# A change to a kernel

A Trainium2 kernel in Tile for eight cores. Each change is traced through the code before it is run; then its result is given, and at the end why.

## The inputs

From the reference program:

~~~python
kernel_name = 'mk_adj_resnorm_d1_adj_r2_ab6410'
_drawn_inputs = setup_float32
def setup_float32(seed: int=0):
    np.random.seed(seed)
    _w = jnp.asarray
    def _rec_inputs():
        import jax
        import jax.numpy as jnp
        _gk = jax.random.key(0)
        x = 7.22e-05 + 1 * jax.random.normal(jax.random.fold_in(_gk, 1), (8, 2048, 128), jnp.float32)
        _a = jax.random.bernoulli(jax.random.fold_in(_gk, 2), 0.0078125, (2048, 2048))
        _a = jnp.logical_or(_a, jnp.swapaxes(_a, -1, -2))
        _a = jnp.logical_or(_a, jnp.eye(2048, dtype=bool))
        _af = _a.astype(jnp.float32)
        _af = _af * jax.random.uniform(jax.random.fold_in(_gk, 3), (2048, 2048), jnp.float32, 0.05, 0.119748)
        adj = _af
        return (x, adj)
    x, adj = _rec_inputs()
    def _L0_gnn_setup():
        import jax, jax.numpy as jnp
        import numpy as np
        B, N, F_IN, F_OUT = (8, 2048, 128, 128)
        key = jax.random.key(0)
        k1, k2, k3 = jax.random.split(key, 3)
        H = jax.random.normal(k1, (B, N, F_IN), dtype=jnp.float32)
        W = jax.random.normal(k2, (F_IN, F_OUT), dtype=jnp.float32) * (1.0 / np.sqrt(F_IN))
        A = jax.random.normal(k3, (N, N), dtype=jnp.float32) * (1.414 * np.sqrt(2.0 / (N + N)))
        return {'H': H, 'W': W, 'A': A}
    _L0_gnn_all = _L0_gnn_setup()
    _L0_gnn_in = {k: v for k, v in _L0_gnn_all.items() if k in ('W',)}
    del _L0_gnn_all
    return {'x': x, 'adj': adj, 'L0_gnn_W': _L0_gnn_in['W']}
def setup_float32(seed=0):
    import zlib
    import numpy as np
    out = dict(_drawn_inputs(seed))
    spreads = {}
    factors = {}
    for name, (base, spread) in spreads.items():
        noise = np.random.default_rng([zlib.crc32(name.encode()), seed]).standard_normal(out[name].shape)
        drawn = base * np.exp(spread * noise) if base else spread * noise
        out[name] = jnp.asarray(drawn.astype(out[name].dtype))
    for name, factor in factors.items():
        out[name] = (out[name] * factor).astype(out[name].dtype)
    return out
def setup_inputs():
    return {k: jnp.asarray(v).astype(jnp.bfloat16) for k, v in setup_float32(0).items()}
~~~

## The kernel

This version passes the check below.

~~~python
import concourse.bass as bass
from concourse import mybir
from concourse.libnrt import PhysicalAddress
from concourse.masks import make_identity
from concourse.replica_groups import get_dma_mask_from_physical, logical_to_physical_core_id
BF = mybir.dt.bfloat16
F32 = mybir.dt.float32
ALU = mybir.AluOpType
ACTF = mybir.ActivationFunctionType
AXX = mybir.AxisListType.X
ENG = mybir.EngineType
XORDER = [0, 7, 1, 6, 2, 5, 4, 3]
HALVED = [7, 6, 5, 4, 3]
ORDERED = {ENG.PE, ENG.Activation, ENG.DVE, ENG.Pool}
B, N, F = 8, 2048, 128
R = 8
ROWS = N // R
EPS = 1e-5
TINY = 1.5e-35
def input_shard_spec():
    return {}
def kernel(tc, ins, outs):
    nc = tc.nc
    x, adj, w = ins["x"], ins["adj"], ins["L0_gnn_W"]
    out = outs[0]
    pid_v = nc.vector.partition_id()
    with (
        tc.sbuf_pool(name="const", bufs=1) as const,
        tc.sbuf_pool(name="work", bufs=3) as work,
        tc.psum_pool(name="psum", bufs=5) as psum,
        tc.psum_pool(name="psumz", bufs=2) as psumz,
        tc.psum_pool(name="psum1", bufs=1) as psum1,
    ):
        with tc.manual_schedule(engines=ORDERED):
            arow = [None] + [const.tile([128, 2, 256], BF, name=f"arow{d}") for d in range(1, 5)]
            acol = [const.tile([128, 2, 256], BF, name=f"acol{d}") for d in range(5)]
            srx = {d: const.tile([128, 2, 256], BF, name=f"srx{d}") for d in range(5, 8)}
            xb = {
                b: const.tile([128, 8, 256], BF, name=f"xb{b}") for b in XORDER
            }
            w_sb = const.tile([128, 128], BF, name="w_sb")
            mine = const.tile([128, 5, 2], F32, name="mine")
            def x_pieces(b, k):
                cuts = {0, 8, 8 - k if k else 4}
                if b == 0:
                    cuts |= {4, 6} | ({2} if k == 4 or k == 0 else set()) if k >= 4 or k == 0 else {2, 4}
                if b in (7, 6, 5):
                    cuts |= {3} if k in (0, 1, 2, 3, 4) else {6 if k == 5 else 4}
                cuts = sorted(cuts)
                return [(lo, hi, (k + lo) % 8) for lo, hi in zip(cuts[:-1], cuts[1:])]
            def x_load(b, k, lo, hi, j):
                xv = x[b].rearrange("(j p t) f -> p j (t f)", t=2, p=128)
                nc.sync.dma_start(out=xb[b][:, lo:hi, :], in_=xv[:, j : j + hi - lo, :])
            ident = const.tile([128, 128], BF, name="ident")
            make_identity(nc, ident[:])
            for arm in tc.SwitchCoreId([ENG.SP, ENG.Pool], n=128):
                k = arm.logical % 8
                own = slice(k * ROWS, (k + 1) * ROWS)
                def load_row(d):
                    j = (k + d) % 8
                    nc.sync.dma_start(
                        out=arow[d][:],
                        in_=adj[own, j * ROWS : (j + 1) * ROWS].rearrange("(h q) m -> q h m", h=2),
                    )
                def load_col(d, eng):
                    j = (k + d) % 8
                    eng.dma_start(
                        out=acol[d][:],
                        in_=adj[j * ROWS : (j + 1) * ROWS, own].rearrange("(p t) n -> p t n", t=2),
                    )
                for d in (2, 3, 4):
                    load_col(d, nc.gpsimd)
                load_col(0, nc.sync)
                load_row(1)
                load_col(1, nc.sync)
                for d in (2, 3, 4):
                    load_row(d)
                for piece in x_pieces(0, k)[:2]:
                    x_load(0, k, *piece)
            yall = {b: const.tile([128, R, 2, 128], BF, name=f"yall{b}") for b in range(B) if b not in HALVED}
            yrecv = {(b, h): const.tile([64, R, 256], BF, name=f"yrecv{b}{h}") for b in HALVED for h in range(2)}
            dext = const.tile([128, 16, 5, 2], F32, name="dext")
            with tc.collective(
                replica_groups=[list(range(8))], shared_outs=[dext[:]] + [t[:] for t in srx.values()] + [t[:] for t in [*yall.values(), *yrecv.values()]],
                sems=5 + 13
            ) as cc:
                dsem, *ysem = cc.sems
                rsem = {d: ysem.pop() for d in (5, 6, 7)}
                lsem = ysem.pop()
                wz = const.tile([128, 512], BF, name="wz")
                nc.vector.memset(wz[:], 0.0)
                ident32 = const.tile([128, 128], F32, name="ident32")
                nc.vector.tensor_copy(ident32[:], ident[:])
                ones = const.tile([128, 1], BF, name="ones")
                nc.vector.memset(ones[:], 1.0)
                warm = const.tile([128, 1], F32, name="warm")
                nc.vector.memset(warm[:], 1.0)
                nc.scalar.activation(warm[:], warm[:], ACTF.Sqrt)
                dyn = const.tile([128, 8], F32, name="dyn")
                nc.vector.memset(dyn[:, bass.ds(pid_v, 1)], 1.0)
                zwarm = psumz.tile([128, 512], F32, name="z")
                for _ in range(5):
                    nc.tensor.matmul(zwarm[:], lhsT=wz[:, 0:128], rhs=wz[:], start=True, stop=True)
                sraw = [const.tile([128, 2, 256], BF, name=f"sraw{d}") for d in range(5)]
                dps = psum1.tile([128, 2], F32, name="dps")
                def s_tile(dst, d, t, first=True):
                    for s in range(2):
                        if d == 0:
                            blk, o = acol[0][:, s, :], dst.rearrange("p (q s) -> p s q", s=2)[:, s, :]
                        else:
                            blk, o = arow[d][:, s, :], dst[:, s * 128 : (s + 1) * 128]
                        nc.tensor.matmul(
                            o,
                            lhsT=blk.rearrange("q (p t) -> q t p", t=2)[:, t, :],
                            rhs=ident[:],
                            start=(first and s == 0),
                            stop=False,
                            skip_group_check=True,
                        )
                    nc.tensor.matmul(
                        dst,
                        lhsT=ident[:],
                        rhs=acol[d][:, t, :],
                        start=False,
                        stop=True,
                        skip_group_check=True,
                    )
                def relu(d, t, sps):
                    part = mine[:, 4 - d, t : t + 1] if d else None
                    if t == (d == 4):
                        nc.scalar.activation(sraw[d][:, t, :], sps, ACTF.Relu, accum_out=part)
                    elif part is None:
                        nc.vector.tensor_scalar(sraw[d][:, t, :], sps, 0.0, None, op0=ALU.max)
                    else:
                        nc.vector.tensor_scalar(sraw[d][:, t, :], sps, 0.0, 0.0, op0=ALU.max, op1=ALU.add, accum_out=part)
                def row_sums(d, t):
                    for s in range(2):
                        nc.tensor.matmul(
                            dps[:, s : s + 1],
                            lhsT=sraw[d][:, t, :].rearrange("p (q s) -> p s q", s=2)[:, s, :],
                            rhs=ones[:],
                            start=(d == 0 and t == 0 and s == 0),
                            stop=(d == 3 and t == 1),
                            skip_group_check=True,
                        )
                def send_blocks():
                    for arm in tc.SwitchCoreId([ENG.Pool], n=128):
                        rank = arm.logical % 8
                        base = arm.logical - rank
                        phys = [logical_to_physical_core_id(base + r, arm.node_id_4) for r in range(8)]
                        for e in (1, 2, 3):
                            to = phys[(rank + e) % 8]
                            dst = PhysicalAddress.from_phys(to, node_id=arm.node_id_4)
                            cc.remote_dma(
                                srx[8 - e][:].rearrange("p t n -> p (t n)"),
                                sraw[e][:].rearrange("p t n -> p (t n)"),
                                remote_sem=rsem[8 - e],
                                local_sem=lsem,
                                pid=dst.pnc,
                                routing_id=dst.rid,
                                dma_engine_mask=get_dma_mask_from_physical(phys[rank], to),
                            )
                todo = []
                for d, t in [(d, t) for d in range(5) for t in range(2)]:
                    sps = psum.tile([128, 512], F32, name="ps")
                    s_tile(sps[:, 0:256], d, t)
                    relu(d, t, sps[:, 0:256])
                    if d < 4:
                        todo.append((d, t))
                    if (d, t) == (1, 1):
                        nc.vector.tensor_copy(xb[0][:, 7, 0:2], sraw[1][:, 1, 0:2])
                    if (d, t) == (3, 1):
                        nc.vector.tensor_copy(xb[0][:, 4, 0:2], sraw[2][:, 1, 0:2])
                        send_blocks()
                    if len(todo) > 3:
                        row_sums(*todo.pop(0))
                while todo:
                    row_sums(*todo.pop(0))
                nc.vector.tensor_scalar(mine[:, 4, :], dps[:, 0:2], TINY, None, op0=ALU.max)
                inc = sum(
                    cc.remote_dma_broadcast_einops(
                        dext[:, c : c + 8].rearrange("p r e s -> p r (e s)"),
                        mine[:].rearrange("p e s -> p (e s)"),
                        remote_sem=dsem,
                        repeat="R p f -> S p R f",
                    )
                    for c in (0, 8)
                )
                for arm in tc.SwitchCoreId([ENG.SP], n=128):
                    k = arm.logical % 8
                    for piece in x_pieces(0, k)[:1:-1]:
                        x_load(0, k, *piece)
                    for piece in x_pieces(7, k):
                        x_load(7, k, *piece)
                    nc.sync.dma_start(out=w_sb[:], in_=w[:, :])
                    for piece in x_pieces(XORDER[2], k):
                        x_load(XORDER[2], k, *piece)
                    for b in XORDER[3:7]:
                        for piece in x_pieces(b, k):
                            x_load(b, k, *piece)
                late_s = {}
                for arm in tc.SwitchCoreId([ENG.Pool], n=128):
                    rank = arm.logical % 8
                    base = arm.logical - rank
                    phys = [logical_to_physical_core_id(base + r, arm.node_id_4) for r in range(8)]
                    for e in (1, 2, 3):
                        mask = get_dma_mask_from_physical(phys[(rank - e) % 8], phys[rank])
                        cc.wait_inc(rsem[8 - e], bin(mask).count("1"), acquire=[srx[8 - e][:]])
                    masks = [get_dma_mask_from_physical(phys[rank], phys[(rank + e) % 8]) for e in (1, 2, 3)]
                    cc.wait_inc(
                        lsem, sum(bin(v).count("1") for v in masks), acquire_for_writing=[sraw[e][:] for e in (1, 2, 3)]
                    )
                spair = [psum.tile([128, 512], F32, name="ps") for _ in range(3)]
                def late_tiles(d):
                    for t in range(2):
                        late_s[d, t] = spair[d - 5][:, t * 256 : (t + 1) * 256]
                        for s in range(2):
                            nc.tensor.matmul(
                                late_s[d, t].rearrange("p (q s) -> p s q", s=2)[:, s, :],
                                lhsT=srx[d][:, s, :].rearrange("q (p t) -> q t p", t=2)[:, t, :],
                                rhs=ident[:],
                                start=(t == 0 and s == 0),
                                stop=(t == 1 and s == 1),
                                skip_group_check=True,
                            )
                late_tiles(7)
                late_tiles(6)
                for _ in range(2):
                    nc.tensor.matmul(zwarm[:], lhsT=wz[:, 0:128], rhs=wz[:], start=True, stop=True)
                cc.wait_inc(dsem, inc, acquire=[dext[:]])
                dall = const.tile([128, 8, 2], F32, name="dall")
                win = dext[:].rearrange("p i e s -> p (i e s)")[:, 40:160]
                gath = bass.AP(win.tensor, win.offset, [list(win.ap[0]), [10, 8], [1, 2], [12, 5]])
                nc.vector.tensor_reduce(dall[:], gath, axis=AXX, op=ALU.add)
                dflat = dall[:].rearrange("p d s -> p (d s)")
                crot = const.tile([128, 16], F32, name="crot")
                dsq = const.tile([128, 2, 16], F32, name="dsq")
                nc.scalar.activation(
                    dsq[:], bass.AP(dflat.tensor, dflat.offset, [list(dflat.ap[0]), [0, 2], [1, 16]]), ACTF.Sqrt
                )
                def inverse(lo, hi):
                    src = dsq[:].rearrange("p c d -> p (c d)")[:, bass.ds(pid_v * 2 + lo, hi - lo)]
                    nc.vector.reciprocal(crot[:, lo:hi], src)
                sp = [const.tile([128, 2, 256], BF, name=f"sp{d}") for d in range(8)]
                epsdh = const.tile([128, 2], F32, name="epsdh")
                dinv = const.tile([128, 2], F32, name="dinv")
                ndinv = const.tile([128, 2], F32, name="ndinv")
                dsafe = const.tile([128, 2], F32, name="dsafe")
                epsd = const.tile([128, 2], F32, name="epsd")
                down = dflat[:, bass.ds(pid_v * 2, 2)]
                nc.vector.scalar_tensor_tensor(dsafe[:], down, TINY, down, op0=ALU.is_le, op1=ALU.add)
                inverse(2, 4)
                inverse(4, 16)
                for _ in range(2):
                    nc.tensor.matmul(zwarm[:, 0:16], lhsT=ident32[:], rhs=dflat, start=True, stop=True)
                late_tiles(5)
                wneg = const.tile([128, 128], BF, name="wneg")
                ORDER = [(d % 8, t) for d in range(1, 9) for t in range(2)]
                class Unit:
                    def __init__(self, b, half=None):
                        self.b, self.half, self.full = b, half, half is None
                        self.split = half == 0 and b in (7, 6, 5)
                        self.n = 2 if self.full else 1
                        self.pool, self.tag = (work, "") if self.full else (const, f"{b}{half}")
                        self.lo, self.hi = (0, 128) if self.full else (half * 64, half * 64 + 64)
                    def scaled_x(self, on_pool=False):
                        self.xd = self.pool.tile([128, self.n, 128], F32, name=f"xd{self.tag}")
                        for s in range(2):
                            o = self.xd[:, s, :] if self.full else self.xd[s * 64 : (s + 1) * 64, 0, :]
                            xo = xb[self.b][self.lo : self.hi, 0, s * 128 : (s + 1) * 128]
                            c = dinv[self.lo : self.hi, s : s + 1]
                            if on_pool:
                                nc.gpsimd.tensor_scalar(o, xo, c, None, op0=ALU.mult)
                            else:
                                nc.scalar.activation(o, xo, ACTF.Copy, scale=c)
                    def start(self):
                        self.z = (psumz if self.full else psum).tile([128, 512], F32, name="z" if self.full else "ps")
                    def main(self, order):
                        for d, t in order:
                            nc.tensor.matmul(
                                self.z[:, 0 : 128 * self.n],
                                lhsT=xb[self.b][:, d, t * 128 : (t + 1) * 128],
                                rhs=sp[d][:, t, 2 * self.lo : 2 * self.hi],
                                start=((d, t) == ORDER[0]),
                                stop=((d, t) == ORDER[-1]),
                            )
                    def copy_z(self):
                        self.zt = self.pool.tile([128, 128 * self.n], BF, name=f"zt{self.tag}")
                        nc.scalar.copy(
                            self.zt[:].rearrange("f (s q) -> f q s", s=2),
                            self.z[:, 0 : 128 * self.n].rearrange("f (q s) -> f q s", s=2),
                        )
                    def project(self):
                        self.ops = psum.tile([128, 512], F32, name="ps")
                        for s in range(self.n):
                            nc.tensor.matmul(
                                self.ops[:, s * 128 : (s + 1) * 128],
                                lhsT=self.zt[:, s * 128 : (s + 1) * 128],
                                rhs=wneg[:],
                                start=(s == 0),
                                stop=True,
                                skip_group_check=True,
                            )
                    def residual(self):
                        self.h = self.pool.tile([128, self.n, 128], BF, name=f"h{self.tag}")
                        nc.vector.scalar_tensor_tensor(
                            self.h[:].rearrange("p s o -> p (s o)"),
                            self.ops[:, 0 : 128 * self.n],
                            0.0,
                            self.xd[:].rearrange("p s o -> p (s o)"),
                            op0=ALU.max,
                            op1=ALU.add,
                        )
                    def stats(self, between=lambda: None):
                        st = self.pool.tile([128, 2, 6], F32, name=f"st{self.tag}")
                        self.mv = self.pool.tile([128, 2, 2], F32, name=f"mv{self.tag}")
                        for s in range(self.n):
                            nc.vector.bn_stats(st[:, s, :], self.h[:, s, :])
                        between()
                        for s in range(self.n):
                            nc.vector.bn_aggr(self.mv[:, s, :], st[:, s, :])
                    def deviation(self):
                        self.rstd = self.pool.tile([128, 2], F32, name=f"rstd{self.tag}")
                        eps = epsd[:] if self.full else epsdh[:, self.half : self.half + 1]
                        for s in range(self.n):
                            nc.scalar.activation(
                                self.rstd[:, s : s + 1], self.mv[:, s, 1:2], ACTF.Sqrt, bias=eps[:, s : s + 1]
                            )
                    def reciprocal(self):
                        nc.vector.reciprocal(self.rstd[:, 0 : self.n], self.rstd[:, 0 : self.n])
                    def normalise(self, s=0):
                        rows, c = slice(0, 128), s
                        if self.full:
                            o = yall[self.b][:, 0, s, :]
                        elif self.split:
                            rows, c = slice(s * 64, (s + 1) * 64), 0
                            o = yrecv[self.b, self.half][:, 0, s * 128 : (s + 1) * 128]
                        else:
                            self.y = const.tile([128, 128], BF, name=f"y{self.tag}")
                            o = self.y[:]
                        nc.vector.tensor_scalar(
                            o,
                            self.h[rows, c, :],
                            self.mv[rows, c, 0:1],
                            self.rstd[rows, c : c + 1],
                            op0=ALU.subtract,
                            op1=ALU.mult,
                        )
                    def keep_own(self):
                        for s in range(2):
                            nc.scalar.copy(
                                yrecv[self.b, self.half][:, 0, s * 128 : (s + 1) * 128],
                                self.y[s * 64 : (s + 1) * 64, :],
                            )
                full = [Unit(b) for b in XORDER if b not in HALVED]
                early = [Unit(7, 0), Unit(6, 0), Unit(5, 0), Unit(4, 0), Unit(4, 1)]
                late = [Unit(3, 0), Unit(3, 1), Unit(5, 1), Unit(6, 1), Unit(7, 1)]
                on_act = {(2, 1), (4, 0), (5, 0), (5, 1), (7, 0), (7, 1)}
                for d, t in ORDER:
                    c = crot[:, 2 * d + t : 2 * d + t + 1]
                    if d >= 5:
                        if (d, t) in on_act:
                            nc.scalar.activation(sp[d][:, t, :], late_s[d, t], ACTF.Copy, scale=c)
                        else:
                            nc.vector.tensor_scalar(sp[d][:, t, :], late_s[d, t], c, None, op0=ALU.mult)
                    elif d == 0:
                        nc.gpsimd.tensor_scalar(sp[d][:, t, :], sraw[d][:, t, :], c, None, op0=ALU.mult)
                    elif (d, t) in on_act:
                        nc.scalar.activation(sp[d][:, t, :], sraw[d][:, t, :], ACTF.Copy, scale=c)
                    else:
                        nc.vector.tensor_scalar(sp[d][:, t, :], sraw[d][:, t, :], c, None, op0=ALU.mult)
                    if (d, t) == (2, 0):
                        inverse(0, 2)
                    if (d, t) == (4, 1):
                        nc.scalar.activation(dinv[:], dsafe[:], ACTF.Sqrt)
                    if (d, t) == (6, 1):
                        nc.vector.tensor_scalar(ndinv[:], dinv[:], -1.0, None, op0=ALU.mult)
                    if d == 0:
                        dg = sp[0][:, t, :].rearrange("p (q s) -> p s q", s=2)[:, t, :]
                        nc.vector.scalar_tensor_tensor(dg, ident[:], ndinv[:, t : t + 1], dg, op0=ALU.mult, op1=ALU.add)
                nc.vector.tensor_scalar(epsd[:], dsafe[:], EPS, None, op0=ALU.mult)
                nc.scalar.mul(wneg[:], w_sb[:], -1.0)
                units = [u for pair in zip(full[:3], early[:3]) for u in pair] + early[3:] + late
                def pair_main(f, h, head, mid):
                    f.start()
                    h.start()
                    f.main(ORDER[:head])
                    mid()
                    f.main(ORDER[head:LAG])
                    for j, step in enumerate(ORDER):
                        h.main([step])
                        f.main(ORDER[j + LAG : j + LAG + 1])
                LAG = 6
                def chain(f, h, then=lambda: None):
                    f.residual()
                    h.residual()
                    f.stats()
                    h.stats()
                    f.deviation()
                    h.deviation()
                    f.reciprocal()
                    f.normalise(0)
                    f.normalise(1)
                    then()
                    h.reciprocal()
                    h.normalise(0)
                    h.normalise(1)
                def hold_last_x():
                    nc.vector.tensor_copy(xb[XORDER[-1]][:, 0, 0:2], sraw[0][:, 0, 0:2])
                    for arm in tc.SwitchCoreId([ENG.SP], n=128):
                        for piece in x_pieces(XORDER[-1], arm.logical % 8):
                            x_load(XORDER[-1], arm.logical % 8, *piece)
                f0, f1, f2 = full
                h0, h1, h2, h3, h4 = early
                l0, l1, l2, l3, l4 = late
                f0.scaled_x()
                for u in (h0, l4, l3):
                    u.scaled_x(on_pool=True)
                pair_main(f0, h0, 5, lambda: None)
                for half in range(2):
                    for s in range(2):
                        nc.vector.tensor_copy(
                            epsdh[s * 64 : (s + 1) * 64, half : half + 1], epsd[half * 64 : (half + 1) * 64, s : s + 1]
                        )
                f0.copy_z()
                h0.copy_z()
                f1.scaled_x()
                h1.scaled_x()
                pair_main(f1, h1, 5, lambda: (f0.project(), h0.project()))
                chain(f0, h0, hold_last_x)
                f1.copy_z()
                h1.copy_z()
                f2.scaled_x()
                pair_main(f2, h2, 5, lambda: (f1.project(), h1.project()))
                h2.scaled_x()
                l2.scaled_x()
                chain(f1, h1)
                h3.scaled_x()
                f2.copy_z()
                h2.copy_z()
                h4.scaled_x()
                h3.start()
                h3.main(ORDER[:8])
                f2.project()
                h3.main(ORDER[8:12])
                h2.project()
                h3.main(ORDER[12:])
                h3.copy_z()
                l0.scaled_x()
                h4.start()
                h4.main(ORDER[:8])
                h3.project()
                h4.main(ORDER[8:])
                f2.residual()
                h2.residual()
                f2.stats()
                h2.stats()
                f2.deviation()
                h4.copy_z()
                h2.deviation()
                l1.scaled_x()
                h3.residual()
                f2.reciprocal()
                f2.normalise(0)
                f2.normalise(1)
                h2.reciprocal()
                h3.stats(lambda: h2.normalise(0))
                def half_main(u, prev):
                    u.start()
                    u.main(ORDER[:8])
                    prev.project()
                    u.main(ORDER[8:])
                def chain_half(u, prev, fill):
                    u.residual()
                    fill()
                    u.stats(prev.reciprocal)
                half_main(l0, h4)
                l0.copy_z()
                h3.deviation()
                chain_half(h4, h3, lambda: h2.normalise(1))
                half_main(l1, l0)
                l1.copy_z()
                h4.deviation()
                chain_half(l0, h4, h3.normalise)
                l0.deviation()
                half_main(l2, l1)
                l2.copy_z()
                h3.keep_own()
                chain_half(l1, l0, h4.normalise)
                l1.deviation()
                half_main(l3, l2)
                l3.copy_z()
                h4.keep_own()
                chain_half(l2, l1, l0.normalise)
                l2.deviation()
                l0.keep_own()
                half_main(l4, l3)
                l4.copy_z()
                l4.project()
                chain_half(l3, l2, l1.normalise)
                l3.deviation()
                l1.keep_own()
                l2.normalise()
                l2.keep_own()
                l4.residual()
                l3.reciprocal()
                l4.stats()
                l4.deviation()
                l3.normalise()
                l3.keep_own()
                l4.reciprocal()
                l4.normalise()
                l4.keep_own()
                outv = out.rearrange("b (r q s) o -> b q r (s o)", r=R, s=2)
                outh = out.rearrange("b (r h q s) o -> b h q r (s o)", r=R, h=2, s=2)
                for arm in tc.SwitchCoreId([ENG.Pool, ENG.SP], n=128):
                    rank = arm.logical % 8
                    base = arm.logical - rank
                    phys = [logical_to_physical_core_id(base + k, arm.node_id_4) for k in range(8)]
                    if rank == 0:
                        cc.wait_entry_barrier(synchronizes=[])
                        total = sum(bin(get_dma_mask_from_physical(phys[k], phys[0])).count("1") for k in range(1, 8))
                        for u, sem in zip(units, ysem):
                            if u.full:
                                cc.wait_inc(sem, total, acquire=[yall[u.b][:]])
                                nc.sync.dma_start(out=outv[u.b], in_=yall[u.b][:].rearrange("q r s o -> q r (s o)"))
                            else:
                                recv = yrecv[u.b, u.half]
                                cc.wait_inc(sem, total if u.split else 2 * total, acquire=[recv[:]])
                                nc.sync.dma_start(out=outh[u.b, u.half], in_=recv[:])
                    else:
                        root = PhysicalAddress.from_phys(phys[0], node_id=arm.node_id_4)
                        for u, sem in zip(units, ysem):
                            if u.full:
                                pieces = [(yall[u.b][:, rank], yall[u.b][:, 0])]
                                pieces = [tuple(v.rearrange("q s o -> q (s o)") for v in pieces[0])]
                            elif u.split:
                                pieces = [(yrecv[u.b, u.half][:, rank], yrecv[u.b, u.half][:, 0])]
                            else:
                                pieces = [
                                    (
                                        yrecv[u.b, u.half][:, rank, s * 128 : (s + 1) * 128],
                                        u.y[s * 64 : (s + 1) * 64, :],
                                    )
                                    for s in range(2)
                                ]
                            for dst, src in pieces:
                                cc.remote_dma(
                                    dst,
                                    src,
                                    remote_sem=sem,
                                    pid=root.pnc,
                                    routing_id=root.rid,
                                    dma_engine_mask=get_dma_mask_from_physical(phys[rank], phys[0]),
                                )
~~~

## The check

Each version is built for the chip and then run in the instruction-level simulator with its race detector on. The run must end, and the outputs must be finite and agree with the reference within bounds. A version can fail by a data race, a semaphore race, a deadlock, NaN or inf, wrong values, a read of memory that it has not written, or a refusal by the build. The simulator fills memory that was never written with NaN and refuses most reads of bytes that still belong to an earlier tile. Tile gives a tile its slot at its first write; tiles of one tag take their slots in the order in which the code first writes them, while other ready work may be reordered; a deadlock over slots is found when the kernel is built.

## Change 1, to the kernel above

~~~diff
--- before.py
+++ after.py
@@ -182,6 +182,7 @@
                         dext[:, c : c + 8].rearrange("p r e s -> p r (e s)"),
                         mine[:].rearrange("p e s -> p (e s)"),
                         remote_sem=dsem,
+                        local_sem=lsem,
                         repeat="R p f -> S p R f",
                     )
                     for c in (0, 8)
@@ -207,9 +208,8 @@
                         mask = get_dma_mask_from_physical(phys[(rank - e) % 8], phys[rank])
                         cc.wait_inc(rsem[8 - e], bin(mask).count("1"), acquire=[srx[8 - e][:]])
                     masks = [get_dma_mask_from_physical(phys[rank], phys[(rank + e) % 8]) for e in (1, 2, 3)]
-                    cc.wait_inc(
-                        lsem, sum(bin(v).count("1") for v in masks), acquire_for_writing=[sraw[e][:] for e in (1, 2, 3)]
-                    )
+                    done = 2 * nc.gpsimd.remote_dma_broadcast_local_sem_inc + sum(bin(v).count("1") for v in masks)
+                    cc.wait_inc(lsem, done, acquire_for_writing=[mine[:]] + [sraw[e][:] for e in (1, 2, 3)])
                 spair = [psum.tile([128, 512], F32, name="ps") for _ in range(3)]
                 def late_tiles(d):
                     for t in range(2):
~~~

### Trace

1. Hunk one adds `local_sem=lsem` to the call inside the `for c in (0, 8)` generator, so both broadcasts now also increment `lsem`. Their source is `mine`, their destinations are the two halves of `dext`, and `dsem` is unchanged. Hunk two replaces the count waited for on `lsem` with `done = 2 * nc.gpsimd.remote_dma_broadcast_local_sem_inc + sum(...)` and adds `mine[:]` to `acquire_for_writing`. No tile, pool tag, PSUM bank or shape changes.

2. Semaphore stock. `sems=5 + 13` gives 18. `dsem, *ysem` leaves 17, the three `rsem` pops leave 14, and `lsem = ysem.pop()` leaves 13. Units number 3 full, 5 early and 5 late, so `zip(units, ysem)` pairs 13 with 13. `lsem` is therefore never used as an output semaphore, and the new increments cannot reach a later `wait_inc(sem, total)`.

3. Who increments `lsem`? First, `send_blocks()` at (d, t) = (3, 1): for e = 1, 2, 3, `local_sem=lsem`. The old wait counts these as the bits of `get_dma_mask_from_physical(phys[rank], phys[(rank + e) % 8])`, the same mask each send uses. Second, the broadcasts for c = 0 and c = 8. A search of the rest finds no other `lsem`: the final `cc.remote_dma` calls pass only `remote_sem=sem`.

4. Can the wait be met by the wrong increments? The Trainium skill's page on DMA warns that two DMAs sharing one semaphore make an intermediate value ambiguous, since one transfer's engine increments can fill another's count. Here there is a single wait on `lsem`, placed after all five issues. If its value is the sum of everything the five add, the ambiguity disappears: only completion of all five reaches it. For rank 0 that is m1 + m2 + m3 + 2L, with m the mask bit counts and L the broadcast constant. Rank 7 has the same form with destinations 0, 1, 2. No wait on a partial value remains. Had hunk one been made without the larger total, the broadcasts could have stood in for block sends; the enlarged `done` closes that.

5. Is 2L the right count? The generator makes exactly two calls, c = 0 and c = 8. Each maps `"R p f -> S p R f"` with a view `dext[:, c : c + 8]` of 8 ranks by 10 values, from `mine` of 10 values per partition. The factor 2 agrees if a call issues one broadcast. The body of the einops helper and the value of the constant are not printed, and the Trainium skill does not say either. The name describes the local increment of one broadcast, and it is read from the Pool engine, where this kernel's remote sends are issued. This count stays the open point: a value too high would hang Pool, a value too low would leave an ambiguous wait.

6. Could Pool stall for ever on the longer wait? The broadcasts need `mine`: slots 0 to 3 are written by the `relu` accumulations for d = 4 down to 1, and slot 4 by `nc.vector.tensor_scalar(mine[:, 4, :], dps[:, 0:2], ...)`. These use ACT, DVE and PE work that precedes this Pool block in program order. None of it needs `srx` or `dext`, which are the first data Pool's waits release. Every core issues its three sends and two broadcasts before it waits on `rsem` or `lsem`, so no ring of cores forms. Local completion of a broadcast does not require the peers to execute their `dsem` wait.

7. What does `acquire_for_writing=[mine[:]]` touch? `mine` is a `const` tile with bufs=1 and its own name. After the broadcasts no line writes or reads it, and the statistics come from `dext`. The acquisition matches the source of the two transfers, as `sraw[1..3]` matches the block sends. It orders nothing against another engine that could wait in return.

8. Neighbours on Pool. Before the block stand the broadcast issues; after it come the `sp[0]` scalings and `scaled_x(on_pool=True)`. They begin later if the broadcasts complete late, which costs time only. `cc.wait_inc(dsem, inc, acquire=[dext[:]])` keeps its count, since `inc` sums the calls' return values, and `remote_sem=dsem` is unaltered. `done` is computed inside the arm from that arm's `masks`, so each core has its own number.

9. Weighing. The riskiest new item is the unified `lsem` count, closed by `done`, which totals three mask counts and two broadcast counts in one wait. Sources, order and semaphore stock hold. The residual risk is the unseen constant or helper, which would show as a hang, a semaphore race or a build refusal. The forecast is a pass.

Verdict before the run: it passes the check (chance of passing: 77 in 100).

### Result

The version passed the check.

## Why change 1 passed

A near version failed with a semaphore race:

~~~text
concourse.bass_interp.WorkerRaceCondition: Worker process crashed during simulation: 2 (exit code 1), 3 (exit code 1), 4 (exit code 1), 6 (exit code 1), 8 (exit code 1)
Worker 2 raised bass_rust.SemaphoreRace: Pool (I-8842) waits for semaphore $115 collective_14_88 >= 40, which can be met by Pool (I-1655) (incremented it to 16), Pool (I-1656) (incremented it to 32), Pool (I-1657) (incremented it to 40) and also by Pool (I-1657) (incremented it to 40), Pool (I-2043) (incremented it to 56), Pool (I-2044) (incremented it to 72): on hardware the wait may pass after either.
(The other workers' errors are in this exception's `raised`, and on stderr.)
~~~

From that version to this one:

~~~diff
--- before.py
+++ after.py
@@ -209,7 +209,6 @@
                         cc.wait_inc(rsem[8 - e], bin(mask).count("1"), acquire=[srx[8 - e][:]])
                     masks = [get_dma_mask_from_physical(phys[rank], phys[(rank + e) % 8]) for e in (1, 2, 3)]
-                    cc.wait_inc(
-                        lsem, sum(bin(v).count("1") for v in masks), acquire_for_writing=[sraw[e][:] for e in (1, 2, 3)]
-                    )
+                    done = 2 * nc.gpsimd.remote_dma_broadcast_local_sem_inc + sum(bin(v).count("1") for v in masks)
+                    cc.wait_inc(lsem, done, acquire_for_writing=[mine[:]] + [sraw[e][:] for e in (1, 2, 3)])
                 spair = [psum.tile([128, 512], F32, name="ps") for _ in range(3)]
                 def late_tiles(d):
@@ -229,5 +228,4 @@
                 for _ in range(2):
                     nc.tensor.matmul(zwarm[:], lhsT=wz[:, 0:128], rhs=wz[:], start=True, stop=True)
-                cc.wait_inc(lsem, 2 * nc.gpsimd.remote_dma_broadcast_local_sem_inc, acquire_for_writing=[mine[:]])
                 cc.wait_inc(dsem, inc, acquire=[dext[:]])
                 dall = const.tile([128, 8, 2], F32, name="dall")
~~~

The easiest place to break was `lsem`, which now counts three block sends from `send_blocks()` and two broadcasts given `local_sem=lsem`. The near version announced these separately: first `sum(bin(v).count("1") for v in masks)`, later `2 * nc.gpsimd.remote_dma_broadcast_local_sem_inc` on the same semaphore.

The message shows why that fails. On worker 2 the steps are 16, 16, 8, then 16 and 16: I-1655 to I-1657 reach 40, and I-2043 and I-2044 bring it to 72. The wait for 40 can be met by the three earlier increments, 16 + 16 + 8. It can equally be met by 8 + 16 + 16, that is I-1657 with I-2043 and I-2044, while two sends are still unfinished. That I-1655 to I-1657 are the block sends and I-2043 and I-2044 the broadcasts is likely from the values and order; the message gives only ids.

The rule, taken from the message, is that a wait which different sets of increments can satisfy is a race, unless the increments it does not count are ordered after the wait or after those it counts.

`done` adds both parts, and `cc.wait_inc(lsem, done, ...)` is the only count left on `lsem`. On worker 2 that is 72, the sum of all five, so no smaller set reaches it. `acquire_for_writing=[mine[:]] + [sraw[e][:] ...]` keeps both groups of sources under that one count.

On a chip. No chip run of this version is shown, and a pass in the simulator leaves that open.

The trace in hindsight. Step 4 decided it: one wait for the full sum, with no partial value left. Its remark about the broadcasts standing in for block sends is the mechanism the near version's message reports.

Step 6 is false in "the first data Pool's waits release" for `dext`: `cc.wait_inc(dsem, inc, acquire=[dext[:]])` without `block_collective=True` executes nothing itself, and DVE, which reads `dext`, waits for that count. No later line writes `mine` or `sraw[1..3]`, so no write has to wait for the count on `lsem`; at the end of the kernel every announced count is waited for.

Step 5 rested on an unseen constant and helper; the near version's message bears it out, 56 − 40 = 16 and 72 − 56 = 16, two broadcasts of 16 each, if those two instructions are the broadcasts.

To carry over. When a second group of transfers is made to increment a semaphore that already counts another, check that no announced value can be reached with an increment that it does not count and that is ordered neither after the wait nor after the increments it counts; one count equal to the sum of all of them leaves none.
